# Expert slot tables: swapping the operands of the one-hot product and turning its result back through the PE

A Trainium2 kernel in raw Bass, reviewed for correctness before it was run.

## The reference

~~~python
import numpy as np
import jax
import jax.numpy as jnp
def _softmax(x, axis=-1):
    return jax.nn.softmax(x, axis=axis)
def _gelu(x):
    return jax.nn.gelu(x, approximate=True)
def _silu(x):
    return jax.nn.silu(x)
def _sigmoid(x):
    return jax.nn.sigmoid(x)
def _layernorm(x, axis=-1, eps=1e-05):
    m = jnp.mean(x, axis=axis, keepdims=True)
    v = jnp.var(x, axis=axis, keepdims=True)
    return (x - m) / jnp.sqrt(v + eps)
def _scatter_add(tgt, idx, src, axis=0):
    return tgt.at[idx].add(src)
def _segment_sum(src, seg, n):
    return jax.ops.segment_sum(src, seg, n)
kernel_name = 'mk_xattn_ffn_d1_seqx_r2_e5b600'
def setup_inputs(seed: int=0):
    np.random.seed(seed)
    _w = jnp.asarray
    def _rec_inputs():
        import jax
        import jax.numpy as jnp
        _rk = jax.random.key(seed)
        x = 7.22e-05 + 1 * jax.random.normal(jax.random.fold_in(_rk, 1), (16, 224, 512), jnp.float32)
        _lenS = 224 - jax.random.randint(jax.random.fold_in(_rk, 7), (16,), 0, max(1, 224 // 4) + 1, jnp.int32)
        _lenS2 = 750 - jax.random.randint(jax.random.fold_in(_rk, 8), (16,), 0, max(1, 750 // 4) + 1, jnp.int32)
        _ctx_768P = jax.random.normal(jax.random.fold_in(_rk, 11), (16, 16, 384), jnp.float32)
        _ctx_768c = jax.random.dirichlet(jax.random.fold_in(_rk, 511), 0.3 * jnp.ones((16,), jnp.float32), (16, 750))
        _ctx_768t = jnp.einsum('bsk,bkd->bsd', _ctx_768c, _ctx_768P)
        _ctx_768t = _ctx_768t * jax.lax.rsqrt(jnp.mean(jnp.square(_ctx_768t)) + 1e-12) * 0.953939
        ctx_768 = -0.000191848 + 0.999787 * (_ctx_768t + 0.3 * jax.random.normal(jax.random.fold_in(_rk, 611), (16, 750, 384), jnp.float32))
        _validS = jnp.arange(224)[None, :] < _lenS[:, None]
        _validS2 = jnp.arange(750)[None, :] < _lenS2[:, None]
        _causal = jnp.tril(jnp.ones((224, 224), dtype=bool))
        mask_BxS2_bk0 = jnp.logical_not(jnp.broadcast_to(_validS2[:, :], (16, 750)))
        return (x, ctx_768, mask_BxS2_bk0)
    x, ctx_768, mask_BxS2_bk0 = _rec_inputs()
    def _L0_xattn_setup():
        import jax, jax.numpy as jnp
        import numpy as np
        HEADS = 8
        DIM_HEAD = 64
        QUERY_DIM = 512
        CONTEXT_DIM = 384
        INNER = HEADS * DIM_HEAD
        key = jax.random.key(seed)
        ks = jax.random.split(key, 8)
        b, n, j = (4, 1024, 1024)
        x = jax.random.normal(ks[0], (b, n, QUERY_DIM), dtype=jnp.float32)
        context = jax.random.normal(ks[1], (b, j, CONTEXT_DIM), dtype=jnp.float32)
        mask = jax.random.randint(ks[2], (b, j), 0, 2).astype(jnp.bool_)
        W_q = jax.random.normal(ks[3], (QUERY_DIM, INNER), dtype=jnp.float32) / np.sqrt(QUERY_DIM)
        W_k = jax.random.normal(ks[4], (CONTEXT_DIM, INNER), dtype=jnp.float32) / np.sqrt(CONTEXT_DIM)
        W_v = jax.random.normal(ks[5], (CONTEXT_DIM, INNER), dtype=jnp.float32) / np.sqrt(CONTEXT_DIM)
        W_o = jax.random.normal(ks[6], (INNER, QUERY_DIM), dtype=jnp.float32) / np.sqrt(INNER)
        b_o = jax.random.normal(ks[7], (QUERY_DIM,), dtype=jnp.float32) * 0.01
        return {'x': x, 'context': context, 'mask': mask, 'W_q': W_q, 'W_k': W_k, 'W_v': W_v, 'W_o': W_o, 'b_o': b_o}
    _L0_xattn_all = _L0_xattn_setup()
    _L0_xattn_in = {k: v for k, v in _L0_xattn_all.items() if k in ('W_q', 'W_k', 'W_v', 'W_o', 'b_o')}
    del _L0_xattn_all
    def _L0_ffn_setup():
        import jax, jax.numpy as jnp
        import numpy as np
        import math
        EMBED_DIM = 512
        FFN_DIM = 2048
        N_EXPERTS = 8
        TOP_K = 2
        CAP_FACTOR = 1.25
        key = jax.random.key(seed)
        k0, k1, k2, k3 = jax.random.split(key, 4)
        B, S = (4, 1024)
        x = jax.random.normal(k0, (B, S, EMBED_DIM), dtype=jnp.float32)
        Wr = jax.random.normal(k1, (EMBED_DIM, N_EXPERTS), dtype=jnp.float32) * 0.02
        W1 = jax.random.normal(k2, (N_EXPERTS, EMBED_DIM, FFN_DIM), dtype=jnp.float32) * 0.02
        W2 = jax.random.normal(k3, (N_EXPERTS, FFN_DIM, EMBED_DIM), dtype=jnp.float32) * 0.02
        return {'x': x, 'Wr': Wr, 'W1': W1, 'W2': W2}
    _L0_ffn_all = _L0_ffn_setup()
    _L0_ffn_in = {k: v for k, v in _L0_ffn_all.items() if k in ('Wr', 'W1', 'W2')}
    del _L0_ffn_all
    return {'x': x, 'ctx_768': ctx_768, 'mask_BxS2_bk0': mask_BxS2_bk0, 'L0_xattn_W_q': _L0_xattn_in['W_q'], 'L0_xattn_W_k': _L0_xattn_in['W_k'], 'L0_xattn_W_v': _L0_xattn_in['W_v'], 'L0_xattn_W_o': _L0_xattn_in['W_o'], 'L0_xattn_b_o': _L0_xattn_in['b_o'], 'L0_ffn_Wr': _L0_ffn_in['Wr'], 'L0_ffn_W1': _L0_ffn_in['W1'], 'L0_ffn_W2': _L0_ffn_in['W2']}
def reference(x, ctx_768, mask_BxS2_bk0, L0_xattn_W_q, L0_xattn_W_k, L0_xattn_W_v, L0_xattn_W_o, L0_xattn_b_o, L0_ffn_Wr, L0_ffn_W1, L0_ffn_W2):
    import jax
    import jax.numpy as jnp
    def _L0_xattn_ref(x, context, mask, W_q, W_k, W_v, W_o, b_o):
        import jax, jax.numpy as jnp
        import numpy as np
        HEADS = 8
        DIM_HEAD = 64
        QUERY_DIM = 512
        CONTEXT_DIM = 384
        INNER = HEADS * DIM_HEAD
        b, n, _ = x.shape
        j = context.shape[1]
        scale = DIM_HEAD ** (-0.5)
        q = (x @ W_q).reshape(b, n, HEADS, DIM_HEAD)
        k = (context @ W_k).reshape(b, j, HEADS, DIM_HEAD)
        v = (context @ W_v).reshape(b, j, HEADS, DIM_HEAD)
        sim = jnp.einsum('bihd,bjhd->bhij', q, k) * scale
        max_neg = -jnp.finfo(sim.dtype).max
        sim = jnp.where(mask[:, None, None, :], sim, max_neg)
        attn = jax.nn.softmax(sim, axis=-1)
        out = jnp.einsum('bhij,bjhd->bihd', attn, v).reshape(b, n, INNER)
        return out @ W_o + b_o
    def _L0_ffn_ref(x, Wr, W1, W2):
        import jax, jax.numpy as jnp
        import numpy as np
        import math
        EMBED_DIM = 512
        FFN_DIM = 2048
        N_EXPERTS = 8
        TOP_K = 2
        CAP_FACTOR = 1.25
        B, S, D = x.shape
        t = B * S
        xf = x.reshape(t, D)
        probs = jax.nn.softmax(xf.astype(jnp.float32) @ Wr, axis=-1)
        topk_probs, topk_experts = jax.lax.top_k(probs, TOP_K)
        cap = max(math.ceil(t * TOP_K * CAP_FACTOR / N_EXPERTS), 1)
        y = jnp.zeros_like(xf)
        for e in range(N_EXPERTS):
            mask = topk_experts == e
            gate = jnp.sum(jnp.where(mask, topk_probs, 0.0), axis=-1)
            has = jnp.any(mask, axis=-1)
            g_masked = jnp.where(has, gate, -jnp.inf)
            vals, idx = jax.lax.top_k(g_masked, cap)
            g = jnp.where(jnp.isfinite(vals), vals, 0.0)
            xe = xf[idx]
            h = jax.nn.relu(xe @ W1[e]) @ W2[e]
            y = y.at[idx].add(g[:, None] * h)
        return y.reshape(B, S, D)
    x = x + _L0_xattn_ref(_layernorm(x, axis=-1), ctx_768, mask_BxS2_bk0, L0_xattn_W_q, L0_xattn_W_k, L0_xattn_W_v, L0_xattn_W_o, L0_xattn_b_o)
    x = x + _L0_ffn_ref(_layernorm(x, axis=-1), L0_ffn_Wr, L0_ffn_W1, L0_ffn_W2)
    return x
_drawn_inputs = setup_inputs
def setup_inputs(seed=0):
    import zlib
    import numpy as np
    out = dict(_drawn_inputs(seed))
    spreads = {}
    factors = {'L0_xattn_b_o': 5.494}
    for name, (base, spread) in spreads.items():
        noise = np.random.default_rng([zlib.crc32(name.encode()), seed]).standard_normal(out[name].shape)
        drawn = base * np.exp(spread * noise) if base else spread * noise
        out[name] = jnp.asarray(drawn.astype(out[name].dtype))
    for name, factor in factors.items():
        out[name] = (out[name] * factor).astype(out[name].dtype)
    return out
~~~

## The kernel before

This version passed the check below.

Parts that the change does not touch are left out, as marked.

~~~python
from contextlib import ExitStack
import concourse.bass as bass
from concourse import mybir
F32 = mybir.dt.float32
F32R = mybir.dt.float32r
I32 = mybir.dt.int32
U32 = mybir.dt.uint32
U8 = mybir.dt.uint8
ALU = mybir.AluOpType
ACT = mybir.ActivationFunctionType
AX = mybir.AxisListType
B, S, D = 16, 224, 512
SK, DC = 750, 384
H, DH = 8, 64
E, F = 8, 2048
NTOK = B * S
CAP = 1120
R = 112
NT = NTOK // R
KC = 125
NKEY = 2 * KC
DCH, CCH = D // 128, DC // 128
HP = H // 2
EPS = 1e-5
BIG = 3.4028234663852886e38
SCALE = -(DH ** -0.5)
NPAIR = B // 2
TP = 4
CAPT = (CAP + 127) // 128
BLK = 3
NBLK = CAPT // BLK
FCH = F // 128
ZCOLS = 128
NDUMP = CAPT * 128
# ... lines 35 to 42 left out
def preamble(nc, T, A):
    with ExitStack() as ctx:
        mrow = ctx.enter_context(nc.sbuf_tensor("mask_rows", [B, SK], U8))
        m01 = ctx.enter_context(nc.sbuf_tensor("mask_any", [B, 4], F32))
        flag_ps = ctx.enter_context(nc.psum_tensor("flag_ps", [128, 512], F32))
        sem = lambda n: ctx.enter_context(nc.semaphore(n))
        b_in, mask_in, cleared, ident_done = sem("b_in"), sem("mask_in"), sem("cleared"), sem("ident_done")
        flag_step, flag_sum, filled = sem("flag_step"), sem("flag_sum"), sem("filled")
        block = ctx.enter_context(nc.Block())
# ... lines 52 to 59 left out
        def _(pool):
            pool.memset(T["ident"][:], 0.0).then_inc(cleared, 1)
            pool.wait_ge(cleared, 1)
            pool.affine_select(out=T["ident"][:], in_=T["ident"][:], compare_op=ALU.not_equal, fill=1.0, base=0,
                               pattern=[[-1, 128]], channel_multiplier=1).then_inc(ident_done, 1)
            pool.memset(T["mhalf"][:], -0.5).then_inc(ident_done, 1)
# ... lines 66 to 68 left out
        def _(dve):
# ... lines 70 to 80 left out
            dve.wait_ge(flag_step, 5)
        @block.tensor
        def _(pe):
            pe.wait_ge(flag_step, 3)
            pe.wait_ge(filled, 2)
            nc.tensor.matmul(flag_ps[0:1, 0:1], m01[:, 2:3], T["ones"][0:B, 0:1], start=True, stop=True).then_inc(flag_sum, 1)
def load_front(sp, T, A, p):
    x = A["x"].rearrange("(q t r) d -> q r t d", t=TP, r=R)[bass.ds(p, 1)]
# ... lines 89 to 93 left out
def clear_dump_rows(sp, T, A):
    for a in range(CAPT):
        sp.dma_start(A["out"][NTOK + a * 128:NTOK + (a + 1) * 128, :].rearrange("r (a n) -> r a n", n=ZCOLS),
                     T["zrow"][:].unsqueeze(1).to_broadcast([128, D // ZCOLS, ZCOLS])).then_inc(T["dump_cleared"], 16)
PARTS = {"wv": (0, CCH), "wq": (CCH, DCH), "wk": (CCH + DCH, CCH), "wo": (2 * CCH + DCH, DCH)}
WCH = 2 * (CCH + DCH)
def chunks_before(name):
    return PARTS[name][0] + PARTS[name][1]
PRO_ORDER = [("fx", 0), ("fx", 1), ("fx", 2), ("fx", 3), ("fc", 0), ("fc", 1), ("fc", 2), ("v", 0), ("v", 1), ("q", 0), ("k", 0)]
ITER_ORDER = [("v", 2), ("v", 3), ("q", 1), ("k", 1), ("q", 2), ("k", 2), ("q", 3), ("k", 3),
# ... lines 104 to 106 left out
SPLIT_AT = {("fc", 0): "wv", ("fc", 2): "wq", ("v", 1): "wk"}
NPRO, NITER = len(PRO_ORDER), len(ITER_ORDER)
SPLIT = ("fx", "fc", "v", "q", "k")
HPRO = NPRO
HITER = sum(k in SPLIT for k, _ in ITER_ORDER)
LAST_ORDER = ITER_ORDER[:8] + [x for x in ITER_ORDER if x[0] in ("wo", "tt", "lg")]
NU = 16
LT = 3
FRONT = [("fx", 0), ("fx", 1), ("fx", 2), ("fx", 3), ("fc", 0), ("fc", 1), ("fc", 2)]
# ... lines 116 to 140 left out
def attention_short(nc, T, A):
    with ExitStack() as ctx:
        def sb(name, shape, dt=F32):
            return ctx.enter_context(nc.sbuf_tensor(name, shape, dt))
        def psum(name):
            return ctx.enter_context(nc.psum_tensor(name, [128, 512], F32))
        def sem(name):
            return ctx.enter_context(nc.semaphore(name))
# ... lines 149 to 157 left out
        P = sb("probs", [R, 4, 2, NKEY])
# ... lines 159 to 164 left out
        NS = len(ring_slots)
# ... lines 166 to 314 left out
        def _(dve):
# ... lines 316 to 437 left out
            iteration(NPAIR - 1, False)
        @block.tensor
        def _(pe):
            ident = T["ident"]
            def product(out, stationary, moving, n, first=True, last=True):
                for c in range(n):
                    for j, (a, b) in enumerate(((0, 0), (0, 1), (1, 0))):
                        mm = nc.tensor.matmul(out, stationary(a, c), moving(b, c), start=first and c == 0 and j == 0,
                                              stop=last and c == n - 1 and j == 2, skip_group_check=True)
                return mm
# ... lines 448 to 451 left out
            def proj(p, nxt, kind, i, n):
# ... lines 453 to 462 left out
                if kind == "fx":
                    pe.wait_ge(xn_done, n)
                    for t in range(TP):
                        mm = nc.tensor.transpose(out[:, t * R:(t + 1) * R], x_sb[:, t, i * 128:(i + 1) * 128], ident[0:R, 0:R])
                elif kind == "fc":
                    pe.wait_ge(c_in, 32 * n)
                    for j in range(TP):
                        mm = nc.tensor.transpose(out[:, j * KC:(j + 1) * KC], c_sb[:, j, i * 128:(i + 1) * 128], ident[0:KC, 0:KC])
                elif kind == "v":
                    if i == 0:
# ... lines 473 to 482 left out
                elif kind == "tt":
                    pe.wait_ge(xn2_done, TP * p + i + 1)
                    for c in range(DCH):
                        mm = nc.tensor.transpose(out[:, c * R:(c + 1) * R], xn2[:, i, c * 128:(c + 1) * 128], ident[0:R, 0:R])
                else:
                    pe.wait_ge(proj_done, ring(p, nxt, "tt", TP - 1) + 1)
                    for c in range(DCH):
                        mm = nc.tensor.matmul(out[0:E, 0:TP * R], T["wr"][:, c, :], x2T[:, c, :], start=c == 0, stop=c == DCH - 1)
                mm.then_inc(proj_mm, 1)
                if kind == "lg":
                    held(pe, passed, lg_copied, p + 1)
                    for t in range(TP):
                        mm = nc.tensor.transpose(out[0:R, TP * R + t * E:TP * R + (t + 1) * E], lgT[:, t * R:(t + 1) * R], ident[0:E, 0:E])
                    mm.then_inc(lg_t, 1)
            def iteration(p, nxt):
                for kind, i in steps(nxt):
# ... lines 499 to 513 left out
                    elif kind == "t":
# ... lines 515 to 517 left out
                        for c in range(2):
                            for it in range(2):
                                mm = nc.tensor.transpose(psT[i % 2][0:KC, c * S + it * R:c * S + (it + 1) * R],
                                                         P[:, i % 4, it, c * KC:(c + 1) * KC], ident[0:R, 0:R])
                        mm.then_inc(t_mm, 1)
                    elif kind == "o":
# ... lines 524 to 542 left out
GSTEPS = 5 + 2 * H + 2
# ... lines 544 to 552 left out
def attention_general(nc, T, A):
    with ExitStack() as ctx:
        def sb(name, shape, dt=F32):
            return ctx.enter_context(nc.sbuf_tensor(f"g_{name}", shape, dt))
        def sem(name):
            return ctx.enter_context(nc.semaphore(f"g_{name}"))
        NK, HALF = SK // KC, SK // 2
        ORDER = general_order()
# ... lines 561 to 569 left out
        ps = [ctx.enter_context(nc.psum_tensor(f"g_ps{i}", [128, 512], F32)) for i in range(2)]
# ... lines 571 to 576 left out
        N = len(ORDER)
        TAKEN = N - 2
# ... lines 579 to 618 left out
        def _(dve):
            dve.sem_inc(taken, 1)
            with dve.Fori(0, B) as b:
# ... lines 622 to 691 left out
                assert done[0] == GSTEPS
        @block.tensor
        def _(pe):
            ident = T["ident"]
            def product(out, stationary, moving, n):
                for c in range(n):
                    mm = nc.tensor.matmul(out, stationary(c), moving(c), start=c == 0, stop=c == n - 1)
                return mm
            pe.wait_ge(w_in, 64)
            with pe.Fori(0, B) as b:
                for n, (kind, i, it) in enumerate(ORDER):
# ... lines 703 to 706 left out
                    if kind == "xT":
                        pe.wait_ge(xn_done, 2 * b + 2)
                        for t in range(2):
                            mm = nc.tensor.transpose(ps[0][:, t * R:(t + 1) * R], x_sb[:, t, i * 128:(i + 1) * 128], ident[0:R, 0:R])
                    elif kind == "cT":
                        pe.wait_ge(c_in, 16 * b + 16)
                        for j in range(NK):
                            at = j % (NK // 2) * KC
                            mm = nc.tensor.transpose(ps[j // (NK // 2)][:, at:at + KC], c_sb[:, j, i * 128:(i + 1) * 128],
                                                     ident[0:KC, 0:KC])
                    elif kind == "v":
                        mm = product(ps[0][0:KC, :], lambda c: cT[:, c, i * KC:(i + 1) * KC], lambda c: wv[:, c, :], CCH)
# ... lines 719 to 724 left out
                    elif kind == "s":
                        for k in range(2):
                            mm = nc.tensor.matmul(ps[k][0:R, 0:HALF], qT[:, mine], kT[:, k * HALF:(k + 1) * HALF], start=True, stop=True)
                    elif kind == "pT":
                        for j in range(NK):
                            at = j % (NK // 2) * R
                            mm = nc.tensor.transpose(ps[j // (NK // 2)][0:KC, at:at + R], P[:, j * KC:(j + 1) * KC], ident[0:R, 0:R])
                    elif kind == "o":
                        mm = product(ps[0][0:R, 0:DH], lambda c: pT[:, c, :], lambda c: v_sb[:, c, i * DH:(i + 1) * DH], NK)
                    elif kind in ("oT", "x2T"):
                        src = o_sb if kind == "oT" else xn2
                        for c in range(DCH):
                            mm = nc.tensor.transpose(ps[0][:, c * R:(c + 1) * R], src[:, it, c * 128:(c + 1) * 128], ident[0:R, 0:R])
                    elif kind == "wo":
                        mm = product(ps[0][0:R, :], lambda c: oT[:, c, :], lambda c: wo[:, c, :], DCH)
# ... lines 740 to 750 left out
PIECES = 4
WPAIRS = FCH // 2
EARLY = 2
EARLY_LO = 1
POOL_PAIRS = 4
BEFORE = 5
# ... lines 757 to 775 left out
def router(nc, T, A):
    with ExitStack() as ctx:
        def sb(name, shape, dt=F32):
            return ctx.enter_context(nc.sbuf_tensor(name, shape, dt))
        def sem(name):
            return ctx.enter_context(nc.semaphore(name))
        z, probs, rest = sb("z", [R, E, NT]), sb("router_probs", [R, E, NT]), sb("rest", [R, E, NT])
        eq, rank, sel = sb("eq", [R, E, NT]), sb("rank", [R, E, NT]), sb("sel", [R, 2, E, NT])
        rank_i, id_i = sb("rank_i", [R, E, NT], I32), sb("id_i", [R, NT], I32)
        iota_i, iota_t, dump_i = sb("iota_i", [R, 128], I32), sb("iota_t_i", [R, CAPT], I32), sb("dump_i", [128, CAPT], I32)
        red, cnt, over = sb("red", [R, 4, NT]), sb("cnt", [R, E]), sb("over", [1, 2])
        more = sb("more_f", [1, E, NBLK])
        ps = ctx.enter_context(nc.psum_tensor("count_ps", [128, 512], F32))
# ... lines 789 to 792 left out
        def _(sp):
            for pair in range(EARLY):
                load_pair(sp, T, A, 0, pair)
            sp.wait_ge(T["dump_cleared"], 16 * CAPT)
        @block.gpsimd
        def _(pool):
            nc.gpsimd.iota(rank_i[:], pattern=[[-1, E], [0, NT]], base=E, channel_multiplier=0).then_inc(iotas, 1)
            nc.gpsimd.iota(id_i[:], pattern=[[R, NT]], base=0, channel_multiplier=1).then_inc(iotas, 1)
            nc.gpsimd.iota(iota_i[:], pattern=[[1, 128]], base=0, channel_multiplier=0).then_inc(iotas, 1)
            nc.gpsimd.iota(iota_t[:], pattern=[[1, CAPT]], base=0, channel_multiplier=0).then_inc(iotas, 1)
            nc.gpsimd.iota(dump_i[:], pattern=[[128, CAPT]], base=NTOK, channel_multiplier=1).then_inc(iotas, 1)
            nc.gpsimd.memset(T["ones_m"][:], 1.0).then_inc(consts, 1)
            nc.gpsimd.memset(T["after"][:], 1.0).then_inc(consts, 1)
# ... lines 806 to 861 left out
        def _(act):
            act.wait_ge(shifted, 1)
            nc.scalar.activation(z[:], z[:], ACT.Exp).then_inc(exped, 1)
            for pair in range(EARLY):
                for j in range(PIECES):
                    split_pair_hi(act, nc, T, 0, pair, j)
        @block.tensor
        def _(pe):
            pe.wait_ge(consts, 5)
            pe.wait_ge(step, T["router_steps"] - 3)
            nc.tensor.matmul(ps[0:R, 0:E], T["ones_m"][:], cnt[:], start=True, stop=True).then_inc(counted, 1)
def threshold(nc, T):
    with ExitStack() as ctx:
        def sb(name, shape, dt=F32):
            return ctx.enter_context(nc.sbuf_tensor(name, shape, dt))
        def sem(name):
            return ctx.enter_context(nc.semaphore(name))
# ... lines 879 to 881 left out
        ps = ctx.enter_context(nc.psum_tensor("th_ps", [128, 512], F32))
        step, part, counted, ranked = sem("th_step"), sem("th_part"), sem("th_counted"), sem("th_ranked")
        BITS = 30
        SETUP, PER = 2, 7
        block = ctx.enter_context(nc.Block())
        @block.vector
        def _(dve):
# ... lines 889 to 918 left out
            then(nc.vector.tensor_tensor(T["keep"][:], above[:], tie[:], ALU.add), n + 9)
        @block.tensor
        def _(pe):
            with pe.Fori(0, BITS + 1) as i:
                pe.wait_ge(part, i + 1)
                nc.tensor.matmul(ps[0:R, 0:E], T["ones_m"][:], cnt[:], start=True, stop=True).then_inc(counted, 1)
            pe.wait_ge(part, BITS + 2)
            nc.tensor.matmul(ps[0:R, 0:E * NT], T["after"][:], flat(tie[:]), start=True, stop=False)
            nc.tensor.matmul(ps[0:R, 0:E * NT], T["ones_m"][:], flat(before[:]), start=False, stop=True).then_inc(ranked, 1)
        @block.gpsimd
        def _(pool):
            pool.wait_ge(step, SETUP + PER * BITS + 9)
        @block.scalar
        def _(act):
            act.wait_ge(step, SETUP + PER * BITS + 9)
        @block.sync
        def _(sp):
            sp.wait_ge(step, SETUP + PER * BITS + 9)
TILES = ((0, 1, 8), (2, 3, 7), (4, 5, 6))
NBLOCKS = E * NBLK
GROUP = 4
GROUPS = NT // GROUP
SLOT_STEPS = 5
TURN_AT = 8
def tile_rows(k, t):
    return min(128, CAP - TILES[k][t] * 128)
def experts(nc, T, A):
    with ExitStack() as ctx:
        def sb(name, shape, dt=F32):
            return ctx.enter_context(nc.sbuf_tensor(name, shape, dt))
        def psum(name):
            return ctx.enter_context(nc.psum_tensor(name, [128, 512], F32))
        def sem(name):
            return ctx.enter_context(nc.semaphore(name))
        w1, w2 = T["w1"], T["w2"]
        xg, ys = T["xg"], T["ys"]
        xT = [[sb(f"xgT{i}_{k}", [128, DCH, BLK * 128], F32R) for k in ("hi", "lo")] for i in range(2)]
        hT = [sb(f"hT_{k}", [128, 2, BLK * 128], F32R) for k in ("hi", "lo")]
        onehot, moves = sb("onehot", [R, 2, GROUP, 128], F32R), sb("moves", [R, NT, CAPT, 4], F32R)
        eq_t = sb("eq_t", [R, NT, CAPT])
        before, pos_i = T["before"], T["pos_i"]
        slot, gsum = sb("slot", [128, CAPT, 4]), sb("gsum", [128, 3, CAPT])
        gid = [sb(f"gid{i}", [128, CAPT], I32) for i in range(2)]
        sid = [sb(f"sid{i}", [128, CAPT], I32) for i in range(2)]
        gate = [sb(f"slot_gate{i}", [128, CAPT]) for i in range(2)]
        psY, psH, psX, psI = [psum(f"psY{i}") for i in range(BLK)], [psum("psH0"), psum("psH1")], [psum("psX0"), psum("psX1")], psum("psI")
        gathered, scattered = sem("gathered"), sem("scattered")
        x_mm, x_hi, x_lo = sem("x_mm"), sem("x_hi"), sem("x_lo")
        h_mm, h_hi, h_lo = sem("h_mm"), sem("h_hi"), sem("h_lo")
        y_mm, y_done = sem("y_mm"), sem("y_done")
        marks, placed, prep = sem("marks"), sem("placed"), sem("prep")
        eq_done, moves_done, onehot_done, slot_mm, slot_step, slots_ready = (
            sem("eq_done"), sem("moves_done"), sem("onehot_done"), sem("slot_mm"), sem("slot_step"), sem("slots_ready"))
        cleared = sem("y_cleared")
        block = ctx.enter_context(nc.Block())
        def cols(k):
            return sum(tile_rows(k, t) for t in range(BLK))
        def refresh(n, f):
            e, k = divmod(n, NBLK)
            if n == 0:
                return (0, BEFORE + f // 2, 2 * (f % 2)) if f < 2 * (WPAIRS - BEFORE) else None
            if k == NBLK - 1 and f >= 2 and e + 1 < E:
                return e + 1, (f - 2) // 2, 2 * (f % 2)
            if k == 0 and f < 2:
                return e, WPAIRS - 1, 2 * f
            return None
        def turned(n, f):
            return f - TURN_AT if n + 1 < NBLOCKS and 0 <= f - TURN_AT < DCH else None
        @block.sync
        def _(sp):
            for e in range(E):
                for pair in range(EARLY if e == 0 else 0, WPAIRS):
                    sp.wait_ge(T["w_lo_done"], PIECES * (WPAIRS * e + pair - 1))
                    load_pair(sp, T, A, e, pair)
            sp.wait_ge(scattered, 16 * CAPT * E)
        @block.gpsimd
        def _(pool):
            def gather(n):
                e, k = divmod(n, NBLK)
                if k == 0:
                    pool.wait_ge(slots_ready, e + 1)
                if n:
                    pool.wait_ge(x_mm, DCH * n)
                for t in range(BLK):
                    m, c = tile_rows(k, t), TILES[k][t]
                    nc.gpsimd.indirect_dma_start(
                        out=xg[0:m, t, :], out_offset=None, in_=A["xn2"],
                        in_offset=bass.IndirectOffsetOnAxis(ap=gid[e % 2][0:m, c:c + 1].bitcast(U32), axis=0)).then_inc(gathered, 16)
            def scatter(n):
                e, k = divmod(n, NBLK)
                for t in range(BLK):
                    m, c = tile_rows(k, t), TILES[k][t]
# ... lines 1011 to 1036 left out
                for f in range(FCH):
                    act.wait_ge(h_mm, FCH * n + f + 1)
                    nc.scalar.activation(hT[0][:, f % 2, 0:m], psH[f % 2][:, 0:m], ACT.Relu).then_inc(h_hi, 1)
                    c = turned(n, f)
                    if c is not None:
                        split_x(n + 1, c)
                    r = refresh(n, f)
                    if r:
                        if n and r[2]:
                            act.wait_ge(y_mm, FCH * n + f - 1)
                        for j in (r[2], r[2] + 1):
                            split_pair_hi(act, nc, T, r[0], r[1], j)
        @block.vector
        def _(dve):
            def split_x(n, c):
                m = cols(n % NBLK)
                dve.wait_ge(x_hi, DCH * n + c + 1)
                nc.vector.tensor_tensor(xT[n % 2][1][:, c, 0:m], psX[c % 2][:, 0:m], f32(xT[n % 2][0][:, c, 0:m]),
                                        ALU.subtract).then_inc(x_lo, 1)
            def slot_tiles(e):
                if e:
                    dve.wait_ge(moves_done, e)
                nc.vector.tensor_tensor(eq_t[:], T["iota_t"][:].unsqueeze(1).to_broadcast([R, NT, CAPT]),
                                        T["slot_tile"][:, e, :].unsqueeze(2).to_broadcast([R, NT, CAPT]),
                                        ALU.is_equal).then_inc(eq_done, 1)
            def slot_moves(e):
                dve.wait_ge(eq_done, e + 1)
                if e:
                    dve.wait_ge(slot_mm, GROUPS * e)
                nc.vector.tensor_tensor(moves[:], eq_t[:].unsqueeze(3).to_broadcast([R, NT, CAPT, 4]),
                                        T["vals"][:, e, :, :].unsqueeze(2).to_broadcast([R, NT, CAPT, 4]),
                                        ALU.mult).then_inc(moves_done, 1)
            def slot_onehot(e, q):
                if GROUPS * e + q >= 2:
                    dve.wait_ge(slot_mm, GROUPS * e + q - 1)
                nc.vector.tensor_tensor(onehot[:, q % 2], T["iota"][:].unsqueeze(1).to_broadcast([R, GROUP, 128]),
                                        T["slot_row"][:, e, q * GROUP:(q + 1) * GROUP].unsqueeze(2).to_broadcast([R, GROUP, 128]),
                                        ALU.is_equal).then_inc(onehot_done, 1)
            def slot_ids(e):
                def then(ins, at):
                    ins.then_inc(slot_step, 1)
                    dve.wait_ge(slot_step, SLOT_STEPS * e + at)
                dve.wait_ge(slot_mm, GROUPS * (e + 1))
                if e >= 2:
                    dve.wait_ge(scattered, 16 * CAPT * (e - 1))
                then(nc.vector.tensor_copy(slot[:], psI[:, 0:CAPT * 4].rearrange("p (a v) -> p a v", v=4)), 1)
                nc.vector.tensor_copy(gid[e % 2][:], slot[:, :, 0])
                nc.vector.tensor_tensor(gate[e % 2][:], slot[:, :, 1], slot[:, :, 2], ALU.add)
                then(nc.vector.tensor_tensor(gsum[:, 0, :], slot[:, :, 3], T["dump"][:], ALU.mult), 2)
                then(nc.vector.tensor_tensor(gsum[:, 1, :], T["dump"][:], gsum[:, 0, :], ALU.subtract), 3)
                then(nc.vector.tensor_tensor(gsum[:, 2, :], gsum[:, 1, :], slot[:, :, 0], ALU.add), 4)
                then(nc.vector.tensor_copy(sid[e % 2][:], gsum[:, 2, :]), 5)
                nc.vector.tensor_copy(slot[:, :, 0], slot[:, :, 3]).then_inc(slots_ready, 1)
            def y_out(n):
                e, k = divmod(n, NBLK)
                dve.wait_ge(y_mm, FCH * (n + 1))
                if n:
                    dve.wait_ge(scattered, 16 * BLK * n)
                for t in range(BLK):
                    m, c = tile_rows(k, t), TILES[k][t]
                    nc.vector.tensor_scalar(ys[0:m, t, :], psY[t][0:m, :], gate[e % 2][0:m, c:c + 1], None, ALU.mult).then_inc(y_done, 1)
            def next_slots(e, f):
                if f == 1:
                    slot_tiles(e)
                if f == 2:
                    slot_moves(e)
                if 3 <= f < 3 + GROUPS:
                    slot_onehot(e, f - 3)
                if f == 3 + GROUPS + 2:
                    slot_ids(e)
            nc.vector.tensor_tensor_scan(flat(before[:]), flat(T["not_first"][:]), flat(T["keep"][:]), 0.0,
                                         ALU.mult, ALU.add).then_inc(prep, 1)
            dve.wait_ge(prep, 1)
            nc.vector.tensor_tensor(before[:], before[:], T["keep"][:], ALU.subtract).then_inc(marks, 1)
            for bank in (*psH, psY[BLK - 1]):
                s = nc.vector.memset(bank[:], 0.0)
            s.then_inc(cleared, 1)
            dve.wait_ge(placed, 1)
            pos = psI[0:R, 0:E * NT].rearrange("p (e t) -> p e t", e=E)
            nc.vector.tensor_copy(pos_i[:, 0], pos).then_inc(prep, 1)
            dve.wait_ge(prep, 2)
            nc.vector.tensor_scalar(pos_i[:, 1], pos_i[:, 0], 7, None, ALU.logical_shift_right).then_inc(prep, 1)
            dve.wait_ge(prep, 3)
            nc.vector.tensor_copy(T["slot_tile"][:], pos_i[:, 1])
            nc.vector.tensor_scalar(pos_i[:, 0], pos_i[:, 0], 127, None, ALU.bitwise_and).then_inc(prep, 1)
            dve.wait_ge(prep, 4)
            nc.vector.tensor_copy(before[:], pos_i[:, 0]).then_inc(prep, 1)
            dve.wait_ge(prep, 5)
            nc.vector.scalar_tensor_tensor(out=flat(before[:]), in0=flat(before[:]), scalar=1.0, in1=flat(T["keep"][:]),
                                           op0=ALU.add, op1=ALU.mult).then_inc(prep, 1)
            dve.wait_ge(prep, 6)
            nc.vector.tensor_scalar(T["slot_row"][:], before[:], -1.0, None, ALU.add).then_inc(prep, 1)
            dve.wait_ge(prep, 7)
            slot_tiles(0)
            slot_moves(0)
            for q in range(GROUPS):
                slot_onehot(0, q)
            slot_ids(0)
            dve.wait_ge(T["w_lo_done"], PIECES * POOL_PAIRS)
            for pair in range(POOL_PAIRS, BEFORE):
                for j in range(PIECES):
                    split_pair_lo(nc.vector, T, 0, pair, j)
            for c in range(DCH):
                split_x(0, c)
            for n in range(NBLOCKS):
                e, k = divmod(n, NBLK)
                for f in range(FCH):
                    m = cols(k)
                    dve.wait_ge(h_hi, FCH * n + f + 1)
                    nc.vector.scalar_tensor_tensor(out=hT[1][:, f % 2, 0:m], in0=psH[f % 2][:, 0:m], scalar=0.0,
                                                   in1=f32(hT[0][:, f % 2, 0:m]), op0=ALU.max, op1=ALU.subtract).then_inc(h_lo, 1)
                    if f == 0 and n:
                        y_out(n - 1)
                    c = turned(n, f)
                    if c is not None:
                        split_x(n + 1, c)
                    r = refresh(n, f)
                    if r:
                        for j in (r[2], r[2] + 1):
                            split_pair_lo(nc.vector, T, r[0], r[1], j)
                    if k == 1 and e + 1 < E:
                        next_slots(e + 1, f)
            y_out(NBLOCKS - 1)
        @block.tensor
        def _(pe):
            def product(out, stationary, moving, chunks, first, last):
                for c in chunks:
                    for j, (a, b) in enumerate(((0, 0), (0, 1), (1, 0))):
                        mm = nc.tensor.matmul(out, stationary(a, c), moving(b, c), start=first and c == chunks[0] and j == 0,
                                              stop=last and c == chunks[-1] and j == 2, skip_group_check=True)
                return mm
            def turn(n, c):
                k = n % NBLK
                if c == 0:
                    pe.wait_ge(gathered, 16 * BLK * (n + 1))
                if DCH * n + c >= 2:
                    pe.wait_ge(x_lo, DCH * n + c - 1)
                at = 0
                for t in range(BLK):
                    m = tile_rows(k, t)
                    mm = nc.tensor.transpose(psX[c % 2][:, at:at + m], xg[0:m, t, c * 128:(c + 1) * 128], T["ident"][0:m, 0:m])
                    at += m
                mm.then_inc(x_mm, 1)
            def hidden(n, f, tiles):
                e, k = divmod(n, NBLK)
                m = cols(k) if tiles == BLK else tiles * 128
                if f == 0:
                    pe.wait_ge(x_lo, DCH * (n + 1))
                if k == 0 and f % 2 == 0:
                    pe.wait_ge(T["w_lo_done"], PIECES * (WPAIRS * e + f // 2 + 1))
                if FCH * n + f >= 2:
                    pe.wait_ge(h_lo, FCH * n + f - 1)
                product(psH[f % 2][:, 0:m], lambda a, c: w1[a][:, c, f * 128:(f + 1) * 128], lambda b, c: xT[n % 2][b][:, c, 0:m],
                        range(DCH), True, True).then_inc(h_mm, 1)
            def output(n, f, tiles):
                pe.wait_ge(h_lo, FCH * n + f + 1)
                for t in range(tiles):
                    m = tile_rows(n % NBLK, t)
                    if f == 0 and n:
                        pe.wait_ge(y_done, BLK * (n - 1) + t + 1)
                    mm = product(psY[t][0:m, :], lambda a, c: hT[a][:, f % 2, t * 128:t * 128 + m], lambda b, c: w2[b][:, f, :],
                                 range(1), f == 0, f == FCH - 1)
                mm.then_inc(y_mm, 1)
            def slot_product(e, q):
                pe.wait_ge(onehot_done, GROUPS * e + q + 1)
                if q == 0:
                    pe.wait_ge(moves_done, e + 1)
                for t in range(GROUP):
                    mm = nc.tensor.matmul(psI[:, 0:CAPT * 4], onehot[:, q % 2, t, :],
                                          moves[:, q * GROUP + t].rearrange("p a v -> p (a v)"),
                                          start=q == 0 and t == 0, stop=q == GROUPS - 1 and t == GROUP - 1, skip_group_check=True)
                mm.then_inc(slot_mm, 1)
            def steps_from_one(n, tiles):
                e, k = divmod(n, NBLK)
                for f in range(1, FCH):
                    hidden(n, f, tiles)
                    c = turned(n, f)
                    if c is not None:
                        turn(n + 1, c)
                    if k == 1 and e + 1 < E and 4 <= f < 4 + GROUPS:
                        slot_product(e + 1, f - 4)
                    output(n, f - 1, tiles)
            def more(n):
                return nc.values_load(T["more"][0:1, n:n + 1], engines=(mybir.EngineType.PE,), min_val=0,
                                      max_val=1, skip_runtime_bounds_check_because="it is a comparison's result")
            pe.wait_ge(marks, 1)
            nc.tensor.matmul(psI[0:R, 0:E * NT], T["after"][:], flat(T["keep"][:]), start=True, stop=False)
            nc.tensor.matmul(psI[0:R, 0:E * NT], T["ones_m"][:], flat(before[:]), start=False, stop=True).then_inc(placed, 1)
            for q in range(GROUPS):
                slot_product(0, q)
            for c in range(DCH):
                turn(0, c)
            pe.wait_ge(cleared, 1)
            hidden(0, 0, BLK)
            full = more(0)
            for n in range(NBLOCKS):
                with pe.If(full == 1):
                    steps_from_one(n, BLK)
                with pe.Else():
                    steps_from_one(n, BLK - 1)
                if n + 1 < NBLOCKS:
                    hidden(n + 1, 0, BLK)
                    full = more(n + 1)
                output(n, FCH - 1, BLK)
def persistent(nc, ctx):
    sb = lambda name, shape, dt=F32: ctx.enter_context(nc.sbuf_tensor(name, shape, dt))
    return {
        "ident": sb("ident", [128, 128]), "ones": sb("ones", [128, 1]), "mhalf": sb("mhalf", [128, TP]), "eps": sb("eps", [128, TP]),
        "minus_one": sb("minus_one", [128, 2]),
        "flag": sb("flag", [1, 1], I32), "logits": sb("logits", [R, E, NT]),
    }
def routing(nc, ctx):
    sb = lambda name, shape, dt=F32: ctx.enter_context(nc.sbuf_tensor(name, shape, dt))
    xg, ys = sb("xg", [128, BLK, D]), sb("ys", [128, BLK, D])
    table = lambda of, i: of[0:R, i // 2, i % 2 * E * NT:(i % 2 + 1) * E * NT].rearrange("p (e t) -> p e t", e=E)
    return {
        "xg": xg, "ys": ys,
        "gate": table(xg, 0), "has": table(xg, 1), "keep": table(xg, 2), "not_first": table(xg, 3), "before": table(xg, 4),
        "gate_hi": table(ys, 0).bitcast(F32R), "pos_i": ys[0:R, 1, :].bitcast(I32).rearrange("p (k e t) -> p k e t", k=2, e=E),
        "vals": sb("vals", [R, E, NT, 4]), "slot_tile": sb("slot_tile", [R, E, NT]), "slot_row": sb("slot_row", [R, E, NT]),
        "ones_m": sb("ones_m", [R, R]), "after": sb("after", [R, R]), "iota": sb("iota", [R, 128]),
        "iota_t": sb("iota_t", [R, CAPT]), "dump": sb("dump", [128, CAPT]),
        "more": sb("more", [1, E * NBLK], I32),
    }
def expert_weights(nc, T, ctx):
    T["w1"] = [ctx.enter_context(nc.sbuf_tensor(f"w1_{k}", [128, DCH, F], F32R)) for k in ("hi", "lo")]
    T["w2"] = [ctx.enter_context(nc.sbuf_tensor(f"w2_{k}", [128, FCH, D], F32R)) for k in ("hi", "lo")]
    T["stage"] = ctx.enter_context(nc.sbuf_tensor("stage", [128, 2, PIECES, 512], F32))
    T["w_in"] = [ctx.enter_context(nc.semaphore(f"w_in{i}")) for i in range(2)]
    T["w_hi_done"], T["w_lo_done"] = (ctx.enter_context(nc.semaphore(f"w_split_{k}")) for k in ("hi", "lo"))
def flag_value(nc, T):
    return nc.values_load(T["flag"][0:1, 0:1], min_val=0, max_val=1, skip_runtime_bounds_check_because="it is a comparison's result")
def build(nc, x, ctx, mask, wq, wk, wv, wo, bo, wr, w1, w2, out):
    A = dict(x=x.rearrange("b s d -> (b s) d"), ctx=ctx, mask=mask.bitcast(U8).rearrange("(b k) -> b k", b=B), wq=wq, wk=wk, wv=wv, wo=wo,
             bo=bo, wr=wr, w1=w1, w2=w2, out=out)
    A["xn2"] = nc.dram_tensor("xn2_rows", [NTOK, D], F32, kind="Internal").ap()
    with ExitStack() as stack:
        T = persistent(nc, stack)
        T["dump_cleared"] = stack.enter_context(nc.semaphore("dump_cleared"))
        with ExitStack() as att:
            sb = lambda name, shape, dt=F32: att.enter_context(nc.sbuf_tensor(name, shape, dt))
# ... lines 1278 to 1281 left out
            T["x_in"], T["c_in"] = (att.enter_context(nc.semaphore(n)) for n in ("x_in", "c_in"))
# ... lines 1283 to 1293 left out
_INS = ["x", "ctx_768", "mask_BxS2_bk0", "L0_xattn_W_q", "L0_xattn_W_k", "L0_xattn_W_v", "L0_xattn_W_o", "L0_xattn_b_o",
        "L0_ffn_Wr", "L0_ffn_W1", "L0_ffn_W2"]
def kernel(**inputs):
# ... lines 1297 to 1302 left out
    for name in _INS:
# ... lines 1304 to 1307 left out
        args.append(nc.dram_tensor(f"in_{name}_dram", a.shape, _mybir.dt.from_np(a.dtype), kind="ExternalInput").ap())
    out = nc.dram_tensor("out_0_dram", (NTOK + NDUMP, D), _mybir.dt.float32, kind="ExternalOutput").ap()
# ... lines 1310 to 1313 left out
~~~

## The change

The product that compacts each expert's tokens into slots used the 128-wide one-hot matrix as stationary and the 36-wide `moves` as moving. The change makes `moves` the stationary operand and the one-hot matrix the moving one, so each product yields 36 rows of 128 slots in `psI[0:36, 0:128]`. VectorE copies those rows to the new `slot_rows`, and TensorE transposes them into `psI[:, 128:164]`, from which `slot_ids` builds ids and gates as before. Two new semaphores, `rows_copied` and `slot_turned`, order the copy, the transpose and the final read, and these steps are spread over hidden chunks 12, 13 and 14 of the middle block of every expert but the last.

~~~diff
--- before.py
+++ after.py
@@ -957,8 +957,9 @@
         onehot, moves = sb("onehot", [R, 2, GROUP, 128], F32R), sb("moves", [R, NT, CAPT, 4], F32R)
         eq_t = sb("eq_t", [R, NT, CAPT])
         before, pos_i = T["before"], T["pos_i"]
         slot, gsum = sb("slot", [128, CAPT, 4]), sb("gsum", [128, 3, CAPT])
+        slot_rows = sb("slot_rows", [CAPT * 4, 128])
         gid = [sb(f"gid{i}", [128, CAPT], I32) for i in range(2)]
         sid = [sb(f"sid{i}", [128, CAPT], I32) for i in range(2)]
         gate = [sb(f"slot_gate{i}", [128, CAPT]) for i in range(2)]
         psY, psH, psX, psI = [psum(f"psY{i}") for i in range(BLK)], [psum("psH0"), psum("psH1")], [psum("psX0"), psum("psX1")], psum("psI")
@@ -968,9 +969,9 @@
         y_mm, y_done = sem("y_mm"), sem("y_done")
         marks, placed, prep = sem("marks"), sem("placed"), sem("prep")
         eq_done, moves_done, onehot_done, slot_mm, slot_step, slots_ready = (
             sem("eq_done"), sem("moves_done"), sem("onehot_done"), sem("slot_mm"), sem("slot_step"), sem("slots_ready"))
-        cleared = sem("y_cleared")
+        cleared, rows_copied, slot_turned = sem("y_cleared"), sem("rows_copied"), sem("slot_turned")
         block = ctx.enter_context(nc.Block())
         def cols(k):
             return sum(tile_rows(k, t) for t in range(BLK))
         def refresh(n, f):
@@ -1071,16 +1072,19 @@
                     dve.wait_ge(slot_mm, GROUPS * e + q - 1)
                 nc.vector.tensor_tensor(onehot[:, q % 2], T["iota"][:].unsqueeze(1).to_broadcast([R, GROUP, 128]),
                                         T["slot_row"][:, e, q * GROUP:(q + 1) * GROUP].unsqueeze(2).to_broadcast([R, GROUP, 128]),
                                         ALU.is_equal).then_inc(onehot_done, 1)
+            def slot_copy(e):
+                dve.wait_ge(slot_mm, GROUPS * (e + 1))
+                nc.vector.tensor_copy(slot_rows[:], psI[0:CAPT * 4, 0:128]).then_inc(rows_copied, 1)
             def slot_ids(e):
                 def then(ins, at):
                     ins.then_inc(slot_step, 1)
                     dve.wait_ge(slot_step, SLOT_STEPS * e + at)
-                dve.wait_ge(slot_mm, GROUPS * (e + 1))
+                dve.wait_ge(slot_turned, e + 1)
                 if e >= 2:
                     dve.wait_ge(scattered, 16 * CAPT * (e - 1))
-                then(nc.vector.tensor_copy(slot[:], psI[:, 0:CAPT * 4].rearrange("p (a v) -> p a v", v=4)), 1)
+                then(nc.vector.tensor_copy(slot[:], psI[:, 128:128 + CAPT * 4].rearrange("p (a v) -> p a v", v=4)), 1)
                 nc.vector.tensor_copy(gid[e % 2][:], slot[:, :, 0])
                 nc.vector.tensor_tensor(gate[e % 2][:], slot[:, :, 1], slot[:, :, 2], ALU.add)
                 then(nc.vector.tensor_tensor(gsum[:, 0, :], slot[:, :, 3], T["dump"][:], ALU.mult), 2)
                 then(nc.vector.tensor_tensor(gsum[:, 1, :], T["dump"][:], gsum[:, 0, :], ALU.subtract), 3)
@@ -1101,9 +1105,11 @@
                 if f == 2:
                     slot_moves(e)
                 if 3 <= f < 3 + GROUPS:
                     slot_onehot(e, f - 3)
-                if f == 3 + GROUPS + 2:
+                if f == 3 + GROUPS + 1:
+                    slot_copy(e)
+                if f == 3 + GROUPS + 3:
                     slot_ids(e)
             nc.vector.tensor_tensor_scan(flat(before[:]), flat(T["not_first"][:]), flat(T["keep"][:]), 0.0,
                                          ALU.mult, ALU.add).then_inc(prep, 1)
             dve.wait_ge(prep, 1)
@@ -1130,8 +1136,9 @@
             slot_tiles(0)
             slot_moves(0)
             for q in range(GROUPS):
                 slot_onehot(0, q)
+            slot_copy(0)
             slot_ids(0)
             dve.wait_ge(T["w_lo_done"], PIECES * POOL_PAIRS)
             for pair in range(POOL_PAIRS, BEFORE):
                 for j in range(PIECES):
@@ -1201,12 +1208,15 @@
                 pe.wait_ge(onehot_done, GROUPS * e + q + 1)
                 if q == 0:
                     pe.wait_ge(moves_done, e + 1)
                 for t in range(GROUP):
-                    mm = nc.tensor.matmul(psI[:, 0:CAPT * 4], onehot[:, q % 2, t, :],
-                                          moves[:, q * GROUP + t].rearrange("p a v -> p (a v)"),
+                    mm = nc.tensor.matmul(psI[0:CAPT * 4, 0:128], moves[:, q * GROUP + t].rearrange("p a v -> p (a v)"),
+                                          onehot[:, q % 2, t, :],
                                           start=q == 0 and t == 0, stop=q == GROUPS - 1 and t == GROUP - 1, skip_group_check=True)
                 mm.then_inc(slot_mm, 1)
+            def slot_turn(e):
+                pe.wait_ge(rows_copied, e + 1)
+                nc.tensor.transpose(psI[:, 128:128 + CAPT * 4], slot_rows[:], T["ident"][0:CAPT * 4, 0:CAPT * 4]).then_inc(slot_turned, 1)
             def steps_from_one(n, tiles):
                 e, k = divmod(n, NBLK)
                 for f in range(1, FCH):
                     hidden(n, f, tiles)
@@ -1214,8 +1224,10 @@
                     if c is not None:
                         turn(n + 1, c)
                     if k == 1 and e + 1 < E and 4 <= f < 4 + GROUPS:
                         slot_product(e + 1, f - 4)
+                    if k == 1 and e + 1 < E and f == 5 + GROUPS:
+                        slot_turn(e + 1)
                     output(n, f - 1, tiles)
             def more(n):
                 return nc.values_load(T["more"][0:1, n:n + 1], engines=(mybir.EngineType.PE,), min_val=0,
                                       max_val=1, skip_runtime_bounds_check_because="it is a comparison's result")
@@ -1223,8 +1235,9 @@
             nc.tensor.matmul(psI[0:R, 0:E * NT], T["after"][:], flat(T["keep"][:]), start=True, stop=False)
             nc.tensor.matmul(psI[0:R, 0:E * NT], T["ones_m"][:], flat(before[:]), start=False, stop=True).then_inc(placed, 1)
             for q in range(GROUPS):
                 slot_product(0, q)
+            slot_turn(0)
             for c in range(DCH):
                 turn(0, c)
             pe.wait_ge(cleared, 1)
             hidden(0, 0, BLK)
~~~

## The check

The check is the build for the chip, then a run in the instruction-level simulator with its race detector on. The run must end, and the outputs must be finite and agree with the reference within bounds. The ways it can end:

A. it passes
B. a data race: two accesses to the same memory (SBUF, PSUM or DRAM) that nothing orders, a PSUM bank conflict among them
C. a semaphore race: a wait that different increments can meet, or an increment or clear that is not ordered with a wait and can change what the wait sees
D. deadlock or hang: instructions wait on each other for ever, whether the build finds the cycle, the simulator stops, or the run times out
E. NaN or inf turns up in an output or on the way
F. wrong values: finite, but they differ from the reference by more than the check allows
G. a read of memory that was never written or still holds another tile's data, or an access out of bounds
H. the build refuses the kernel: no space, an operand or instruction that the hardware rules do not allow, or a check of the builder such as low-precision accumulation
I. the chip stops the program with an error

## The review, before the run

Constants: CAPT = 9, so CAPT*4 = 36. NT = 32, GROUPS = 8, FCH = 16, NBLK = 3.

**psI, one bank, written by PE and read by DVE.**
- Products write `psI[0:36, 0:128]`. `slot_copy` reads that region after `dve.wait_ge(slot_mm, GROUPS * (e + 1))`, which covers all eight groups.
- The transpose writes columns 128:164 only after `pe.wait_ge(rows_copied, e + 1)`. PE therefore never writes the bank while DVE reads it.
- `slot_ids` reads after `dve.wait_ge(slot_turned, e + 1)`, and its `then(..., 1)` waits for that read to finish.
- The next expert's first product waits on `onehot_done`, which DVE posts later in its program, so the write cannot overtake the read.
- At start, DVE reads the position table in `psI[0:R, 0:256]` and waits on `prep` before it makes any one-hot. That read precedes the first product.

**slot_rows, single buffer.** DVE writes it and PE reads it behind `rows_copied`. The next `slot_copy` follows the previous `slot_ids` in DVE order, and that one waited for `slot_turned`. Safe.

**moves and onehot.** `slot_moves` still waits for `slot_mm` at 8e, and `slot_onehot` for `GROUPS * e + q - 1`. Changing which operand is stationary does not move the completion increment.

**Written bits.**
- A 36-row `start=True` product clears quadrants 0 and 1 of the bank, and its successors accumulate in the same columns.
- The transpose comes after the group's `stop`, uses other columns, and starts afresh as the `psX` transposes do.
- No PE write to `psI` falls between one expert's eight groups. The next expert begins with `start=True` again.

**Counts.** Each expert adds one to `rows_copied` and one to `slot_turned`. `slot_turn` sits in `steps_from_one`, which is emitted in both the If and the Else; one of them runs. Expert 0 has its own calls before the loop, and experts 1 to 7 come from the k == 1 blocks. Totals are 8 increments against 8 waits each.

**Deadlock.**
- DVE runs `slot_copy` at f = 12. It needs `hidden(n, 12)` and product 7, which PE issues at f = 11.
- PE runs `slot_turn` at f = 13, after `hidden(n, 13)`, which needs `h_lo` only through f = 11. DVE's f = 12 work depends on nothing after `slot_turn`.
- DVE runs `slot_ids` at f = 14, where it already needs `hidden(n, 14)`, issued after the transpose.
- All indices stay below 16. ACT has no `refresh` work in k == 1 blocks.
- In the prologue, `slot_copy(0)` and `slot_ids(0)` pair with `slot_turn(0)`, which precedes `turn(0, c)`. No cycle.
- The one-step delay of `slots_ready` is harmless, since PE first needs that expert's gather at f = 8 of the k == 2 block.

**Layout.** Row `(a v)`, column p transposes to partition p, column `(a v)`, which matches `rearrange("p (a v) -> p a v", v=4)`. The identity is 36 by 36 for a 36-partition input. All 128 partitions and all 36 columns are written before they are read.

**Numerics.** Each slot receives at most one nonzero term. Both operands were already F32R tensors, and the file uses F32R on both sides of matmuls elsewhere. The fp32 transpose follows the path `xg` already takes, so token ids stay exact.

**Build.**
- `slot_rows` costs 512 bytes per partition. Visible tensors live in this phase add up to about 1.6 KB persistent, 20.0 KB routing, 147.5 KB weights and 41.0 KB local, or 210,092 bytes. The new total is 210,604.
- The Trainium skill's SBUF page puts the usable size at about 208 KiB, or 212,992 bytes. Small-tensor padding adds a few hundred, so it fits with under 2.4 KB left.
- PSUM stays at eight banks.
- An F32R matmul with 36 output partitions is a new shape. It starts at partition 0 with even extents, and the skill's PSUM page says F32R forces the full column group.

Least trusted: the build side, meaning the narrow SBUF margin with some allocation lines hidden, and the 36-column F32R stationary operand.

Chances: A 0.88, B 0.02, C 0.01, D 0.02, E 0.005, F 0.02, G 0.01, H 0.03, I 0.005.

Forecast: A

## The result

The version passed the check. It also gave the right result on a Trainium2 chip.

## Which parts matter

Each of these was run through the same check:

- the change without its part at lines 1079 to 1082 (from `dve.wait_ge(slot_mm, GROUPS * (e + 1))`) of the kernel before: read memory that it had not written, or went out of bounds ("RuntimeError: Attempt to read data for psum tensor psI (id: 21) accessed memory that's potentially conflicting with /   - psJ1 (line 146, ")

## Why

**The reader moved with the layout.** The product used to fill `psI[:, 0:CAPT * 4]` on 128 partitions. It now fills `psI[0:CAPT * 4, 0:128]`, which is 36 partitions by 128 columns. The old reader would no longer find its data there, so `slot_ids` now reads `psI[:, 128:128 + CAPT * 4]` after `dve.wait_ge(slot_turned, e + 1)`.

The run with lines 1079 to 1082 put back decides this point. There `slot_ids` waits on `slot_mm` again and reads columns 0 to 35 on all partitions. The simulator refused the read of `psI` as "potentially conflicting with" `psJ1`.

The code explains it. Since `psI` took the bank, the position product had written those columns on rows 0 to 111 (`psI[0:R, 0:E * NT]`), and the new product had written rows 0 to 35. Rows 112 to 127 were never written through `psI`. The message names no partitions, so this part is read from the code. Rows 36 to 111 would have held stale positions, finite but wrong.

**One bank, two engines.** PE and DVE take turns on `psI`:
- PE's eight groups come first, and `slot_copy` waits for all of them: `dve.wait_ge(slot_mm, GROUPS * (e + 1))`.
- PE's transpose waits for the copy: `pe.wait_ge(rows_copied, e + 1)`.
- DVE's last read waits for the transpose through `slot_turned`.
- That read is complete before DVE goes on, because `then(..., 1)` waits on `slot_step`. The next expert's products wait on `onehot_done`, which DVE posts later still.

The use of separate columns does not order anything, since the bank is the same. Without the wait on `rows_copied`, PE could read `slot_rows` and write the bank during DVE's copy (not run).

**slot_rows has one buffer.** DVE writes it again only in a later `slot_copy`. That call follows a `slot_ids` which waited for the transpose that reads it.

**Placement.** For experts 1 to 7, the last product is at f = 4 + 7 = 11. The copy is at f = 3 + 8 + 1 = 12, the transpose at f = 5 + 8 = 13, and the read at f = 3 + 8 + 3 = 14.

DVE's copy at f = 12 comes after its wait for `h_hi`, which needs `hidden(n, 12)`. In PE order that call and the last product both precede `slot_turn`, so nothing the copy waits for stands behind the transpose. Had the copy moved to f = 14, it would need `hidden(n, 14)`, which stands behind `slot_turn` in PE order. PE would wait for `rows_copied` and DVE for that hidden product, for ever (not run).

**Counts.** Expert 0 has its own `slot_copy(0)` and `slot_turn(0)`. Experts 1 to 7 each get one of both from a k == 1 block. `slot_turn` is in both the If and the Else body, of which one runs. Each new semaphore therefore ends at 8, against waits up to 8.

**Values.** The swap transposes the product, and the turn restores partition p and column `(a v)`. `rearrange("p (a v) -> p a v", v=4)` therefore reads what it read before.

**Not settled.** Only one part was left out in a run. The waits on `rows_copied` and `slot_turned` were not each removed alone. Nothing printed tells which of the If and Else bodies ran, or whether the change is faster.

## On a chip

A simulator pass alone leaves open how the chip's written bits behave for a 36-row output: the Trainium skill's PSUM page says they go by 32-partition quadrant, so rows 36 to 63 get their bits set although no data is written there. The code does not depend on it, since the transpose writes other columns and the next group begins with `start=True`. The right result on a Trainium2 chip closes the question for these inputs.

## The review in hindsight

The forecast was right. The deciding step was to follow `psI` from the product through the copy and the transpose to the final read, with the wait at each handover, and then to place f = 11, 12, 13 and 14 in both engines' program orders.

The line "All 128 partitions and all 36 columns are written before they are read" names the property that the run with lines 1079 to 1082 put back violates.

Two steps were thinner than they read. "Small-tensor padding adds a few hundred" has no source in what is printed; the build's success closed the space question. The claim that the transpose "starts afresh as the `psX` transposes do" rests on a flag that is not printed. The stronger argument is that the same `nc.tensor.transpose` call reuses the `psX` columns throughout the version that already passed, so an accumulating transpose would have spoiled that version.

## What to carry to other kernels

When a matmul's operands are swapped, its output comes out transposed: what lay along the partitions lies along the columns, and the partition count can change. List every reader of that PSUM region and check that each partition it reads is written in the new layout: the run with the old reader kept was stopped at its read of `psI`, and by the code rows 112 to 127 of what it read were never written through `psI`. Where an added step crosses two engines and back, check each handover for its own wait, because the Trainium skill's PSUM page says two engines in the same bank and quadrant at the same time collide even at different columns.
